# Moving the transposed row-max hand-off from `p_x` to `sc`, and running the query copy one batch ahead in the ScalarE order

A Trainium2 kernel in raw Bass, reviewed for correctness before it was run.

## The reference

~~~python
import numpy as np
import jax
import jax.numpy as jnp
def _softmax(x, axis=-1):
    return jax.nn.softmax(x, axis=axis)
def _gelu(x):
    return jax.nn.gelu(x, approximate=True)
def _silu(x):
    return jax.nn.silu(x)
def _sigmoid(x):
    return jax.nn.sigmoid(x)
def _layernorm(x, axis=-1, eps=1e-05):
    m = jnp.mean(x, axis=axis, keepdims=True)
    v = jnp.var(x, axis=axis, keepdims=True)
    return (x - m) / jnp.sqrt(v + eps)
def _scatter_add(tgt, idx, src, axis=0):
    return tgt.at[idx].add(src)
def _segment_sum(src, seg, n):
    return jax.ops.segment_sum(src, seg, n)
kernel_name = 'mk_xattn_seq_d1_seqx_r4_10e815'
def setup_inputs(seed: int=0):
    np.random.seed(seed)
    _w = jnp.asarray
    def _rec_inputs():
        import jax
        import jax.numpy as jnp
        _rk = jax.random.key(seed)
        x = -0.0002928 + 1 * jax.random.normal(jax.random.fold_in(_rk, 1), (32, 256, 256), jnp.float32)
        _lenS = 256 - jax.random.randint(jax.random.fold_in(_rk, 7), (32,), 0, max(1, 256 // 4) + 1, jnp.int32)
        _lenS2 = 256 - jax.random.randint(jax.random.fold_in(_rk, 8), (32,), 0, max(1, 256 // 4) + 1, jnp.int32)
        _ctx_1024P = jax.random.normal(jax.random.fold_in(_rk, 11), (32, 16, 256), jnp.float32)
        _ctx_1024c = jax.random.dirichlet(jax.random.fold_in(_rk, 511), 0.3 * jnp.ones((16,), jnp.float32), (32, 256))
        _ctx_1024t = jnp.einsum('bsk,bkd->bsd', _ctx_1024c, _ctx_1024P)
        _ctx_1024t = _ctx_1024t * jax.lax.rsqrt(jnp.mean(jnp.square(_ctx_1024t)) + 1e-12) * 0.953939
        ctx_1024 = -1.39393e-06 + 0.999914 * (_ctx_1024t + 0.3 * jax.random.normal(jax.random.fold_in(_rk, 611), (32, 256, 256), jnp.float32))
        _validS = jnp.arange(256)[None, :] < _lenS[:, None]
        _validS2 = jnp.arange(256)[None, :] < _lenS2[:, None]
        _causal = jnp.tril(jnp.ones((256, 256), dtype=bool))
        mask_BxSxS2_bk1 = jnp.broadcast_to(_validS2[:, None, :], (32, 256, 256))
        return (x, ctx_1024, mask_BxSxS2_bk1)
    x, ctx_1024, mask_BxSxS2_bk1 = _rec_inputs()
    def _L0_xattn_setup():
        import jax, jax.numpy as jnp
        import numpy as np
        B, S, D, H = (2, 512, 256, 16)
        HD = D // H
        EPS = 1e-05
        key = jax.random.key(seed)
        ks = jax.random.split(key, 9)
        q = jax.random.normal(ks[0], (B, S, D), dtype=jnp.float32)
        k = jax.random.normal(ks[1], (B, S, D), dtype=jnp.float32)
        v = jax.random.normal(ks[2], (B, S, D), dtype=jnp.float32)
        sc = 1.0 / np.sqrt(D)
        wq = jax.random.normal(ks[3], (D, D), dtype=jnp.float32) * sc
        wk = jax.random.normal(ks[4], (D, D), dtype=jnp.float32) * sc
        wv = jax.random.normal(ks[5], (D, D), dtype=jnp.float32) * sc
        wo = jax.random.normal(ks[6], (D, D), dtype=jnp.float32) * sc
        gamma = jnp.ones((D,), dtype=jnp.float32)
        beta = jnp.zeros((D,), dtype=jnp.float32)
        causal = ~jnp.tril(jnp.ones((S, S), dtype=bool))
        mask = jnp.broadcast_to(causal, (B, S, S))
        return {'q': q, 'k': k, 'v': v, 'wq': wq, 'wk': wk, 'wv': wv, 'wo': wo, 'gamma': gamma, 'beta': beta, 'mask': mask}
    _L0_xattn_all = _L0_xattn_setup()
    _L0_xattn_in = {k: v for k, v in _L0_xattn_all.items() if k in ('wq', 'wk', 'wv', 'wo', 'gamma', 'beta')}
    del _L0_xattn_all
    return {'x': x, 'ctx_1024': ctx_1024, 'mask_BxSxS2_bk1': mask_BxSxS2_bk1, 'L0_xattn_wq': _L0_xattn_in['wq'], 'L0_xattn_wk': _L0_xattn_in['wk'], 'L0_xattn_wv': _L0_xattn_in['wv'], 'L0_xattn_wo': _L0_xattn_in['wo'], 'L0_xattn_gamma': _L0_xattn_in['gamma'], 'L0_xattn_beta': _L0_xattn_in['beta']}
def reference(x, ctx_1024, mask_BxSxS2_bk1, L0_xattn_wq, L0_xattn_wk, L0_xattn_wv, L0_xattn_wo, L0_xattn_gamma, L0_xattn_beta):
    import jax
    import jax.numpy as jnp
    def _L0_xattn_ref(q, k, v, wq, wk, wv, wo, gamma, beta, mask):
        import jax, jax.numpy as jnp
        import numpy as np
        B, S, D, H = (2, 512, 256, 16)
        HD = D // H
        EPS = 1e-05
        Bq, Lq, _ = q.shape
        Lk = k.shape[1]
        qs = (q @ wq).reshape(Bq, Lq, H, HD).transpose(0, 2, 1, 3)
        ks_ = (k @ wk).reshape(Bq, Lk, H, HD).transpose(0, 2, 1, 3)
        vs = (v @ wv).reshape(Bq, Lk, H, HD).transpose(0, 2, 1, 3)
        scores = jnp.einsum('bhqd,bhkd->bhqk', qs, ks_) / jnp.sqrt(jnp.float32(HD))
        scores = jnp.where(mask[:, None, :, :], -jnp.inf, scores)
        attn_w = jax.nn.softmax(scores, axis=-1)
        attn = jnp.einsum('bhqk,bhkd->bhqd', attn_w, vs)
        attn = attn.transpose(0, 2, 1, 3).reshape(Bq, Lq, H * HD)
        out = attn @ wo + q
        mu = jnp.mean(out, axis=-1, keepdims=True)
        var = jnp.mean((out - mu) ** 2, axis=-1, keepdims=True)
        return (out - mu) / jnp.sqrt(var + EPS) * gamma + beta
    x = _L0_xattn_ref(x, ctx_1024, ctx_1024, L0_xattn_wq, L0_xattn_wk, L0_xattn_wv, L0_xattn_wo, L0_xattn_gamma, L0_xattn_beta, mask_BxSxS2_bk1)
    return x
_drawn_inputs = setup_inputs
def setup_inputs(seed=0):
    import zlib
    import numpy as np
    out = dict(_drawn_inputs(seed))
    spreads = {'L0_xattn_gamma': (1.0, 0.2), 'L0_xattn_beta': (0.0, 0.1)}
    factors = {}
    for name, (base, spread) in spreads.items():
        noise = np.random.default_rng([zlib.crc32(name.encode()), seed]).standard_normal(out[name].shape)
        drawn = base * np.exp(spread * noise) if base else spread * noise
        out[name] = jnp.asarray(drawn.astype(out[name].dtype))
    for name, factor in factors.items():
        out[name] = (out[name] * factor).astype(out[name].dtype)
    return out
~~~

## The kernel before

This version passed the check below.

Parts that the change does not touch are left out, as marked.

~~~python
import concourse.bass as bass
from concourse import mybir
from contextlib import ExitStack
F32 = mybir.dt.float32
F32R = mybir.dt.float32r
BF16 = mybir.dt.bfloat16
U8 = mybir.dt.uint8
U16 = mybir.dt.uint16
I32 = mybir.dt.int32
ACT = mybir.ActivationFunctionType
ALU = mybir.AluOpType
AX = mybir.AxisListType
P = 128
BIG = 2.0 ** 100
EPS = 1e-5
N_CONST = 15
UNROLL = 4
PEEL = 6
class Batch:
    def __init__(self, t, c):
        self.t, self.c = t, c
        self.n = c if isinstance(t, int) and t == 0 else t * UNROLL + c
        self.ring = c % UNROLL
        self.side = c % 2
        self.round = c // UNROLL if isinstance(t, int) else t + c // UNROLL
        self.turn = c // 2 if isinstance(t, int) else t * (UNROLL // 2) + c // 2
    def __add__(self, n):
        return Batch(self.t, self.c + n)
    def __sub__(self, n):
        return Batch(self.t, self.c - n)
    def from_(self, n):
        return self.c >= n
    def exists(self, batches):
        return not isinstance(self.t, int) or self.c < batches
def build(nc, x, ctx_in, mask, wq, wk, wv, wo, gamma, beta, out):
    B, S, D = x.shape
    SK = ctx_in.shape[1]
    H, HD = 16, 16
    SCALE = float(HD) ** -0.5
    QT = S // P
    DT = D // P
    BK = 64
    ALL = SK // BK
    HG = P // HD
    NG = H // HG
    NP = H // 2
    PQ = 32
    LOOKS = 4
    HH = HG // 2
    HALF = [slice(0, BK), slice(BK, P)]
    ctx = ExitStack()
    with ctx:
        def sb(name, shape, dt=F32):
            return ctx.enter_context(nc.sbuf_tensor(name, shape, dt))
        def pb(name, shape, dt=F32):
            return ctx.enter_context(nc.psum_tensor(name, shape, dt))
        def sem(name):
            return ctx.enter_context(nc.semaphore(name))
        ident = sb("ident", [P, P])
        ident_b = sb("ident_b", [P, P], BF16)
        head_rows = sb("head_rows", [P, HG])
# ... lines 62 to 80 left out
        cT = sb("cT", [P, DT, ALL * BK])
        q_mask = [[sb(f"q_mask{h}{n}", [P, ALL, NG, S], F32R) for n in range(2)] for h in range(2)]
        q_max = [[sb(f"q_max{h}{n}", [P, NG, S], F32R) for n in range(2)] for h in range(2)]
        q_rest = [[sb(f"q_rest{h}{n}", [P, NG, S], F32R) for n in range(2)] for h in range(2)]
        kT_hi = sb("kT_hi", [P, NG, ALL, BK], F32R)
# ... lines 86 to 90 left out
        all_max = sb("all_max", [P, QT * H])
        neg_max = sb("neg_max", [P, QT, 2, BK])
        probs = sb("probs", [P, NP, S])
        sums = sb("sums", [P, NG * S])
        recips = sb("recips", [P, NG * S])
# ... lines 96 to 110 left out
        one_block = sb("one_block", [1, 1], I32)
        sc = pb("sc", [P, NP * S])
        p_x = pb("p_x", [P, 512])
        p_q = pb("p_q", [P, 512])
        p_y = pb("p_y", [P, 512])
# ... lines 116 to 128 left out
        class Way:
            def __init__(self, name, blocks):
# ... lines 131 to 141 left out
                self.x_rounded = sem_("x_rounded")
                self.x_copied = sem_("x_copied")
                self.c_copied = sem_("c_copied")
                self.m_copied = sem_("m_copied")
# ... lines 146 to 152 left out
                self.q_rounded = sem_("q_rounded")
                self.q_copied = sem_("q_copied")
                self.q_rest = sem_("q_rest")
                self.v_copied = sem_("v_copied")
                self.max_mm = sem_("max_mm")
                self.max_red = sem_("max_red")
                self.all_max = sem_("all_max")
                self.neg_max = sem_("neg_max")
                self.max_turned = sem_("max_turned")
                self.max_copied = sem_("max_copied")
                self.score = [sem_(f"score{n}") for n in range(2)]
                self.exp = [sem_(f"exp{n}") for n in range(2)]
                self.sums = sem_("sums")
                self.pv = sem_("pv")
                self.sums_copied = sem_("sums_copied")
                self.pv_copied = sem_("pv_copied")
                self.recip = sem_("recip")
# ... lines 170 to 182 left out
            def leads(self, b):
                return self.PB == 1 or b.side == 0
            def tiles(self, b):
                return (b.n if self.PB == 1 else b.turn) + 1
            def tile(self, b):
                return b.ring * self.TILES // self.PB
            def blk(self, b, kb):
                return b.side if self.PB == 2 else kb
        last_block, all_blocks = Way("last", 1), Way("all", ALL)
        block = ctx.enter_context(nc.Block())
# ... lines 193 to 209 left out
        def _(sp):
# ... lines 211 to 219 left out
            def program(w):
                c_v = ctx_in.rearrange("(m n) (t p) d -> m n p t d", n=w.PB, p=P)
                def load_ctx(b):
                    if b.from_(UNROLL):
                        sp.wait_ge(w.c_turned, w.tiles(b) - UNROLL // w.PB)
                    for n in range(w.PB):
                        rows = HALF[n] if w.PB == 2 else slice(0, P)
                        sp.dma_start(c_in[rows, w.tile(b):w.tile(b) + w.TILES, :],
                                     c_v[bass.ds(w.tiles(b) - 1, 1), n, (BK if w.PB == 2 else 0):, w.K0 // P:, :]
                                     .squeeze(0)).then_inc(w.c_loaded[b.ring], 16)
                def store(b):
                    sp.wait_ge(w.y, b.n + 1)
                    sp.dma_start(o_v[bass.ds(b.n, 1), :, :, :].squeeze(0),
                                 y[b.side][:, :, :]).then_inc(w.stored[b.side], 16)
                def slot(i):
                    if w.leads(i):
# ... lines 236 to 248 left out
        def _(pool):
            made = [0]
            def step(ins):
                made[0] += 1
                ins.then_inc(s_const, 1)
                pool.wait_ge(s_const, made[0])
            step(pool.memset(ident[:, :], 0.0))
            step(pool.affine_select(out=ident[:, :], in_=ident[:, :], compare_op=ALU.not_equal, fill=1.0, base=0,
                                    pattern=[[-1, P]], channel_multiplier=1))
            step(pool.memset(head_rows[:, :], 1.0))
# ... lines 259 to 275 left out
            def program(w):
                KB = w.KB
                def spread(b, kT, to, copied, spread_):
                    pool.wait_ge(copied, w.tiles(b))
                    if b.from_(w.PB):
                        pool.wait_ge(w.exp[1], (b.n + 1 - w.PB) * KB)
                    for kb in range(KB):
                        n = w.blk(b, kb)
                        for half in range(2):
                            r, heads = HALF[half], slice(half * HH, (half + 1) * HH)
                            last = pool.tensor_tensor(
                                to[r, n, :, heads, :],
                                kT[r, :, n, :].bitcast(F32).unsqueeze(2).to_broadcast([BK, NG, HH, BK]),
                                head_rows[r, heads].unsqueeze(1).unsqueeze(3).to_broadcast([BK, NG, HH, BK]),
                                ALU.mult)
                            if half == 1:
# ... lines 292 to 304 left out
                def scales(b):
                    m = b.side
                    pool.wait_ge(w.var, b.n + 1)
                    if b.from_(2):
# ... lines 309 to 316 left out
                def affine(b):
                    m = b.side
                    pool.wait_ge(w.zn, b.n + 1)
                    pool.tensor_tensor(zg[:, :, :], zn[m][:, :, :],
                                       gamma_sb[:, :].unsqueeze(1).to_broadcast([P, QT, D]),
                                       ALU.mult).then_inc(w.zg, 1)
                    pool.wait_ge(w.zg, b.n + 1)
                    if b.from_(2):
                        pool.wait_ge(w.stored[m], b.turn * 16)
                    pool.tensor_tensor(y[m][:, :, :], zg[:, :, :],
                                       beta_sb[:, :].unsqueeze(1).to_broadcast([P, QT, D]),
                                       ALU.add).then_inc(w.y, 1)
                spread_hi(Batch(0, 0))
                spread_lo(Batch(0, 0))
                def slot(i):
                    more = (i + 1).exists(B)
                    if more:
                        spread_hi(i + 1)
                    if i.from_(3):
                        affine(i - 3)
                    if i.from_(1):
                        quotients(i - 1)
                    if more:
                        spread_lo(i + 1)
                    if i.from_(2):
# ... lines 342 to 346 left out
                    affine(Batch(0, b))
            take_way(pool, program)
        @block.scalar
        def _(act):
            m_v = mask.rearrange("b (p t) k -> p b t k", t=QT)
            for n in range(LOOKS):
                r = slice(n * B // LOOKS, (n + 1) * B // LOOKS)
                act.dma_start(m_in[:, r.start * QT:r.stop * QT, :].rearrange("p (b t) k -> p b t k", t=QT),
                              m_v[:, r, :, :]).then_inc(s_mask_in[n], 16)
            act.dma_start(gamma_sb[:, :], gamma.partition_broadcast(P)).then_inc(s_affine, 16)
            act.dma_start(beta_sb[:, :], beta.partition_broadcast(P)).then_inc(s_affine, 16)
            act.wait_ge(s_const, N_CONST)
            for half in range(2):
                r, heads = HALF[1 - half], slice(half * HH, (half + 1) * HH)
                for n in range(ALL):
                    act.activation(k_hi[r, n, :, heads, :],
                                   ident[r, r].unsqueeze(1).unsqueeze(2).to_broadcast([BK, NG, HH, BK]), ACT.Copy)
                    last = act.activation(k_lo[r, n, :, heads, :], head_of_key[r, :, :, :], ACT.Copy)
            last.then_inc(s_const_k, 1)
            for n in range(LOOKS):
                act.wait_ge(s_mask_in[n], 16)
            def program(w):
                KB = w.KB
                def mask_addend(b):
                    for t in range(QT):
                        last = act.activation(
                            mask_b[b.side][:, t, 0:KB, :, :],
                            m_in[:, bass.ds(b.n * QT + t, 1), w.K0:].squeeze(1).rearrange("p (k c) -> p k c", k=KB)
                            .unsqueeze(2).to_broadcast([P, KB, 2, BK]), ACT.Copy, scale=-BIG)
                    last.then_inc(w.mask, 1)
                def copies(b):
                    act.wait_ge(w.x_turned, b.n + 1)
                    if b.from_(1):
                        act.wait_ge(w.q_proj, b.n)
                    act.activation(x_hi[:, :, :], p_x[:, :].rearrange("p (t s) -> p t s", t=DT),
                                   ACT.Copy).then_inc(w.x_rounded, 1)
                    if w.leads(b):
                        act.wait_ge(w.c_turned, w.tiles(b))
                        act.activation(cT[:, :, 0:w.TILES * P],
                                       p_k[:, 0:DT * w.TILES * P].rearrange("p (t c) -> p t c", t=DT),
                                       ACT.Copy).then_inc(w.c_copied, 1)
                    act.wait_ge(w.m_turned, b.n + 1)
                    for half in range(2):
                        r = HALF[1 - half]
                        for g in range(NG):
                            last = act.activation(q_mask[half][b.side][r, 0:KB, g, :],
                                                  mask_ps[r, 0:KB * S].rearrange("p (k s) -> p k s", k=KB), ACT.Copy)
                    last.then_inc(w.m_copied, 1)
                def round_q(b):
                    act.wait_ge(w.q_proj, b.n + 1)
                    for half in range(2):
                        r = HALF[half]
                        for kb in range(KB):
                            last = act.activation(q_mask[half][b.side][r, kb, :, :],
                                                  p_q[r, :].rearrange("p (g s) -> p g s", g=NG), ACT.Copy)
                    last.then_inc(w.q_rounded, 1)
                def copy_q(b):
                    act.wait_ge(w.q_rounded, b.n + 1)
                    for half in range(2):
                        r = HALF[half]
                        last = act.activation(q_max[half][b.side][r, :, :],
                                              q_mask[half][b.side][r, 0, :, :].bitcast(F32), ACT.Copy)
                    last.then_inc(w.q_copied, 1)
                def max_rows(b):
                    act.wait_ge(w.max_turned, b.n + 1)
                    for half in range(2):
                        r = slice((1 - half) * BK, (1 - half) * BK + H)
                        last = act.activation(q_max[half][b.side][r, :, :],
                                              p_x[r, 0:S].unsqueeze(1).to_broadcast([H, NG, S]), ACT.Copy)
                    last.then_inc(w.max_copied, 1)
                def v_copies(b):
                    act.wait_ge(w.v_proj, w.tiles(b))
                    if w.PB == 2 and b.from_(4):
                        act.wait_ge(w.pv, b.n - 2)
                    for t in range(w.TILES):
                        for n in range(2):
                            to = b.ring + n if w.PB == 2 else b.side * ALL + 2 * t + n
                            for half in range(2):
                                last = act.activation(
                                    v_pair[HALF[half], to, :, half * HD:(half + 1) * HD],
                                    p_y[HALF[n], t * D:(t + 1) * D]
                                    .rearrange("p (j h d) -> p j h d", h=2, d=HD)[:, :, half, :], ACT.Copy)
                    last.then_inc(w.v_copied, 1)
                def exps(b, kb):
                    half = NP // 2
                    for a in range(2):
                        act.wait_ge(w.score[a], b.n * KB + (kb + 1))
                        act.activation(
                            probs[:, a * half:(a + 1) * half, :],
                            sc[:, a * half * S:(a + 1) * half * S].rearrange("p (j s) -> p j s", j=half),
                            ACT.Exp, scale=SCALE).then_inc(w.exp[a], 1)
                def attn_copies(b):
                    act.wait_ge(w.sums, b.n + 1)
                    if b.from_(1):
                        act.wait_ge(w.attn, b.n)
                    act.activation(sums[:, :], p_x[:, :], ACT.Copy).then_inc(w.sums_copied, 1)
                    act.wait_ge(w.pv, (b.n + 1) * KB)
                    act.activation(attn_raw[:, :], p_k[:, :], ACT.Copy).then_inc(w.pv_copied, 1)
                def normalise(b):
                    m = b.side
                    act.wait_ge(w.shift, b.n + 1)
                    if b.from_(2):
                        act.wait_ge(w.zg, b.n - 1)
                    for t in range(QT):
                        last = act.activation(zn[m][:, t, :], z[m][:, t, :], ACT.Identity, bias=shift[m][:, t:t + 1],
                                              scale=rstd[m][:, t:t + 1])
                    last.then_inc(w.zn, 1)
                mask_addend(Batch(0, 0))
                mask_addend(Batch(0, 1))
                copies(Batch(0, 0))
                round_q(Batch(0, 0))
                v_copies(Batch(0, 0))
                def slot(i):
                    more = (i + 1).exists(B)
                    if more:
                        copies(i + 1)
                    if i.from_(3):
                        normalise(i - 3)
                    max_rows(i)
                    copy_q(i)
                    if more:
                        round_q(i + 1)
                    exps(i, 0)
                    if (i + 2).exists(B):
                        mask_addend(i + 2)
                    if more and w.leads(i + 1):
                        v_copies(i + 1)
                    for kb in range(1, KB):
                        exps(i, kb)
                    attn_copies(i)
                slots(act, slot)
                for b in range(B - 3, B):
                    normalise(Batch(0, b))
            take_way(act, program)
        @block.vector
        def _(dve):
            dve.wait_ge(s_const, N_CONST)
            dve.tensor_copy(ident_b[:, :], ident[:, :])
            for n in range(2):
                for half in range(2):
                    r = HALF[1 - half]
                    dve.tensor_copy(q_max[half][n][r, :, :], zeros[r, :].rearrange("p (g s) -> p g s", g=NG))
                    dve.tensor_copy(q_rest[half][n][r, :, :],
                                    zeros[r, :].rearrange("p (g s) -> p g s", g=NG))
            last = dve.tensor_copy(neg_max[:, :, :, :], zeros[:, 0:QT * P].rearrange("p (q n c) -> p q n c", q=QT, n=2))
            last.then_inc(s_const_r, 1)
            for n in range(LOOKS):
                r = slice(n * B * QT // LOOKS, (n + 1) * B * QT // LOOKS)
                dve.wait_ge(s_mask_in[n], 16)
                dve.tensor_reduce(least[:, n:n + 1], m_in[:, r, 0:SK - BK].bitcast(U16), AX.XY,
                                  ALU.min).then_inc(s_look, 1)
            dve.wait_ge(s_weights, 64)
            dve.tensor_copy(wq_hi[:, :, :], wq_in[:, :, :]).then_inc(s_split, 1)
            dve.wait_ge(s_split, 1)
            dve.tensor_tensor(wq_lo[:, :, :], wq_in[:, :, :], wq_hi[:, :, :].bitcast(F32),
                              ALU.subtract).then_inc(s_split, 1)
            dve.wait_ge(s_look, LOOKS)
            dve.tensor_reduce(least_row[:, :], least[:, :], AX.X, ALU.min).then_inc(s_look, 1)
            dve.wait_ge(s_look_turned, 1)
            dve.tensor_reduce(least_all[:, :], p_q[0:1, 0:P], AX.X, ALU.min).then_inc(s_look, 1)
            dve.wait_ge(s_look, LOOKS + 2)
            dve.tensor_scalar(one_block[:, :], least_all[:, :], 257.0, None, ALU.is_ge).then_inc(s_one_block, 1)
            def program(w):
                KB = w.KB
                def k_copies(b):
                    dve.wait_ge(w.k_proj, w.tiles(b))
                    if b.from_(1):
                        dve.wait_ge(w.k_lo_spread, b.n * KB)
                    n = 2 * w.TILES
                    ps = p_k[:, 0:NG * n * BK].rearrange("p (g k c) -> p g k c", g=NG, k=n)
                    hi, lo = kT_hi[:, :, 0:n, :], kT_lo[:, :, 0:n, :]
                    dve.tensor_copy(hi, ps).then_inc(w.k_rounded, 1)
                    dve.wait_ge(w.k_rounded, w.tiles(b))
                    dve.tensor_tensor(lo, ps, hi.bitcast(F32), ALU.subtract).then_inc(w.k_copied, 1)
                def x_rest(b):
                    if b.from_(1):
                        dve.wait_ge(w.q_proj, b.n)
                    dve.wait_ge(w.x_rounded, b.n + 1)
                    dve.tensor_tensor(x_lo[:, :, :], p_x[:, :].rearrange("p (t s) -> p t s", t=DT),
                                      x_hi[:, :, :].bitcast(F32), ALU.subtract).then_inc(w.x_copied, 1)
                def q_rests(b):
                    dve.wait_ge(w.q_rounded, b.n + 1)
                    for half in range(2):
                        r = HALF[half]
                        last = dve.tensor_tensor(q_rest[half][b.side][r, :, :],
                                                 p_q[r, :].rearrange("p (g s) -> p g s", g=NG),
                                                 q_mask[half][b.side][r, 0, :, :].bitcast(F32), ALU.subtract)
                    last.then_inc(w.q_rest, 1)
                def maxima(b):
                    for kb in range(KB):
                        dve.wait_ge(w.max_mm, b.n * KB + (kb + 1))
                        dve.tensor_reduce(row_max[:, kb, :], sc[:, :].rearrange("p (r c) -> p r c", c=BK), AX.X,
                                          ALU.max).then_inc(w.max_red, 1)
                    dve.wait_ge(w.max_red, (b.n + 1) * KB)
                    if KB > 1:
                        dve.tensor_reduce(all_max[:, :], row_max[:, :, :].rearrange("p k r -> p r k"), AX.X,
                                          ALU.max).then_inc(w.all_max, 1)
                        dve.wait_ge(w.all_max, b.n + 1)
                    dve.tensor_scalar(neg_max[:, :, :, 0:H],
                                      (all_max[:, :] if KB > 1 else row_max[:, 0, :])
                                      .rearrange("p (q h) -> p q h", h=H).unsqueeze(2).to_broadcast([P, QT, 2, H]),
                                      -BIG / 2, -1.0, ALU.max, ALU.mult).then_inc(w.neg_max, 1)
                def residual(b):
                    dve.wait_ge(w.out_mm, b.n + 1)
                    if b.from_(2):
                        dve.wait_ge(w.zn, b.n - 1)
                    dve.tensor_tensor(z[b.side][:, :, :], p_y[:, :].rearrange("p (t d) -> p t d", t=QT),
                                      x_in[b.ring][:, :, :], ALU.add).then_inc(w.z, 1)
                def reciprocals(b, half):
                    c = slice(half * S, (half + 1) * S)
                    if half == 0:
                        dve.wait_ge(w.sums_copied, b.n + 1)
                        if b.from_(1):
                            dve.wait_ge(w.attn, b.n)
# ... lines 561 to 568 left out
                def statistics(b):
                    dve.wait_ge(w.z, b.n + 1)
                    for t in range(QT):
                        last = dve.bn_stats(stats[:, t, :], z[b.side][:, t, :])
                    last.then_inc(w.stats, 1)
                def variance_waits(b):
# ... lines 575 to 577 left out
                def variance(b):
                    m = b.side
                    for t in range(QT):
                        last = dve.bn_aggr(moments[m][:, t, :], stats[:, t, :])
# ... lines 582 to 588 left out
                def slot(i):
                    more = (i + 1).exists(B)
                    if more:
                        x_rest(i + 1)
                    if i.from_(1):
                        reciprocals(i - 1, 0)
                    if more and w.leads(i + 1):
                        k_copies(i + 1)
                    if i.from_(2):
# ... lines 598 to 602 left out
                    if i.from_(2):
                        variance(i - 2)
                    if more:
                        q_rests(i + 1)
                        maxima(i + 1)
# ... lines 608 to 618 left out
        def _(pe):
            pe.wait_ge(s_const, N_CONST)
            pe.wait_ge(s_const_r, 1)
            pe.wait_ge(s_look, LOOKS + 1)
            pe.transpose(p_q[0:1, 0:P], least_row[:, :], ident[:, :]).then_inc(s_look_turned, 1)
            pe.wait_ge(s_weights, 64)
            pe.wait_ge(s_split, 2)
            pe.wait_ge(s_const_k, 1)
            def program(w):
                KB, TK = w.KB, w.TILES * P
                def turn(b):
# ... lines 630 to 636 left out
                    if b.from_(2):
                        pe.wait_ge(w.sums_copied, b.n - 1)
                    for t in range(DT):
                        for q in range(QT):
                            last = pe.transpose(p_x[:, t * S + q * P:t * S + (q + 1) * P],
                                                x_in[n][:, q, t * P:(t + 1) * P], ident[:, :])
                    last.then_inc(w.x_turned, 1)
                    if w.leads(b):
                        if b.from_(2):
                            pe.wait_ge(w.pv_copied, b.n - 1)
                        for t in range(DT):
                            for k in range(w.TILES):
                                last = pe.transpose(p_k[:, t * TK + k * P:t * TK + (k + 1) * P],
                                                    c_in[:, w.tile(b) + k, t * P:(t + 1) * P], ident[:, :])
                        last.then_inc(w.c_turned, 1)
                    for kb in range(KB):
                        for q in range(QT):
                            last = pe.transpose(mask_ps[:, kb * S + q * P:kb * S + (q + 1) * P],
                                                mask_b[b.side][:, q, kb, :, :], ident_b[:, :])
                    last.then_inc(w.m_turned, 1)
                def project_k(b):
                    pe.wait_ge(w.c_copied, w.tiles(b))
                    for g in range(NG):
                        for t in range(DT):
                            last = pe.matmul(p_k[:, g * TK:(g + 1) * TK], wk_in[:, t, g * P:(g + 1) * P],
                                             cT[:, t, 0:TK], start=(t == 0), stop=(t == DT - 1))
                    last.then_inc(w.k_proj, 1)
                def project_q(b):
                    pe.wait_ge(w.m_copied, b.n + 1)
                    pe.wait_ge(w.x_copied, b.n + 1)
                    for g in range(NG):
                        parts = [(wl, xr, t) for wl, xr in ((wq_hi, x_hi), (wq_lo, x_hi), (wq_hi, x_lo))
                                 for t in range(DT)]
                        for n, (wl, xr, t) in enumerate(parts):
                            last = pe.matmul(p_q[:, g * S:(g + 1) * S], wl[:, t, g * P:(g + 1) * P], xr[:, t, :],
                                             start=(n == 0), stop=(n == len(parts) - 1))
                    last.then_inc(w.q_proj, 1)
                def project_v(b):
                    if b.from_(3):
                        pe.wait_ge(w.z, b.n - 2)
                    for k in range(w.TILES):
                        for t in range(DT):
                            last = pe.matmul(p_y[:, k * D:(k + 1) * D], cT[:, t, k * P:(k + 1) * P], wv_sb[:, t, :],
                                             start=(t == 0), stop=(t == DT - 1))
                    last.then_inc(w.v_proj, 1)
                def max_scores(b):
                    pe.wait_ge(w.m_copied, b.n + 1)
                    pe.wait_ge(w.q_rounded, b.n + 1)
                    pe.wait_ge(w.k_hi_spread, (b.n + 1) * KB)
                    if b.from_(1):
                        pe.wait_ge(w.exp[1], b.n * KB)
                    for kb in range(KB):
                        if kb:
                            pe.wait_ge(w.max_red, b.n * KB + kb)
                        n = w.blk(b, kb)
                        for q in range(QT):
                            for g in range(NG):
                                for half in range(2):
                                    c = (q * NG + g) * HG + half * HH
                                    last = pe.matmul(sc[:, c * BK:(c + HH) * BK],
                                                     q_mask[half][b.side][:, kb, g, q * P:(q + 1) * P],
                                                     k_hi[:, n, g, half * HH:(half + 1) * HH, :],
                                                     start=True, stop=True)
                        last.then_inc(w.max_mm, 1)
                def turn_max(b):
                    pe.wait_ge(w.neg_max, b.n + 1)
                    if (b + 1).exists(B):
                        pe.wait_ge(w.x_copied, b.n + 2)
                    else:
                        pe.wait_ge(w.sums_copied, B - 1)
                    for q in range(QT):
                        last = pe.transpose(p_x[:, q * P:(q + 1) * P], neg_max[:, q, :, :], ident[:, :])
                    last.then_inc(w.max_turned, 1)
                def scores(b, kb):
                    m, n = b.side, w.blk(b, kb)
                    if kb == 0:
                        pe.wait_ge(w.max_copied, b.n + 1)
                        pe.wait_ge(w.k_lo_spread, (b.n + 1) * KB)
                        pe.wait_ge(w.q_copied, b.n + 1)
                        pe.wait_ge(w.q_rest, b.n + 1)
                    else:
                        pe.wait_ge(w.exp[1], b.n * KB + kb)
                    for j in range(NP):
                        to = sc[:, j * S:(j + 1) * S]
                        g, c = j // (NP // NG), j % (NP // NG)
                        half = 2 * c // HH
                        hi, lo = (k[:, n, g, 2 * c:2 * c + 2, :] for k in (k_hi, k_lo))
                        pe.matmul(to, hi, q_mask[half][m][:, kb, g, :], start=True, stop=False)
                        pe.matmul(to, hi, q_rest[half][m][:, g, :], start=False, stop=False)
                        last = pe.matmul(to, lo, q_max[half][m][:, g, :], start=False, stop=True)
                        if j % (NP // 2) == NP // 2 - 1:
                            last.then_inc(w.score[j // (NP // 2)], 1)
                def weigh(b, kb):
                    if kb == 0:
                        pe.wait_ge(w.v_copied, w.tiles(b))
                        if (b + 1).exists(B):
                            if w.leads(b + 1):
                                pe.wait_ge(w.k_copied, w.tiles(b + 1))
                            elif b.from_(1):
                                pe.wait_ge(w.pv_copied, b.n)
                        else:
                            pe.wait_ge(w.pv_copied, B - 1)
                    v = b.ring if w.PB == 2 else b.side * ALL + kb
                    for g in range(NG):
                        pe.wait_ge(w.exp[g], b.n * KB + (kb + 1))
                        for to, left in ((p_x, None), (p_k, v_pair)):
                            for c in range(NP // NG):
                                j = g * (NP // NG) + c
                                last = pe.matmul(to[c * PQ:(c + 1) * PQ, g * S:(g + 1) * S],
                                                 ones_pair[:, :] if left is None else left[:, v, j, :],
                                                 probs[:, j, :], start=(kb == 0 and g == 0), stop=(kb == KB - 1),
                                                 skip_group_check=True)
                            if left is None and g == NG - 1 and kb == KB - 1:
                                last.then_inc(w.sums, 1)
                    last.then_inc(w.pv, 1)
                def out_project(b):
                    pe.wait_ge(w.attn, b.n + 1)
                    if (b + 2).exists(B):
                        pe.wait_ge(w.v_copied, w.tiles(b + 2))
                    for q in range(QT):
                        for g in range(NG):
                            last = pe.matmul(p_y[:, q * D:(q + 1) * D], attn[:, g * S + q * P:g * S + (q + 1) * P],
                                             wo_sb[:, g, :], start=(g == 0), stop=(g == NG - 1))
                    last.then_inc(w.out_mm, 1)
                def project(b):
                    project_k(b)
                    project_q(b)
                    project_v(b)
                turn(Batch(0, 0))
                project(Batch(0, 0))
                max_scores(Batch(0, 0))
                def slot(i):
                    more = (i + 1).exists(B)
                    if more:
                        turn(i + 1)
                    if i.from_(2):
                        out_project(i - 2)
                    if more and w.leads(i + 1):
                        project_k(i + 1)
                    turn_max(i)
                    if more:
                        project_q(i + 1)
                    scores(i, 0)
                    if more and w.leads(i + 1):
                        project_v(i + 1)
                    weigh(i, 0)
                    for kb in range(1, KB):
                        scores(i, kb)
                        weigh(i, kb)
                    if more:
                        max_scores(i + 1)
                slots(pe, slot)
                out_project(Batch(0, B - 2))
# ... lines 790 to 792 left out
_INS = ['x', 'ctx_1024', 'mask_BxSxS2_bk1', 'L0_xattn_wq', 'L0_xattn_wk', 'L0_xattn_wv', 'L0_xattn_wo',
        'L0_xattn_gamma', 'L0_xattn_beta']
def kernel(**inputs):
# ... lines 796 to 800 left out
    for name in _INS:
        a = np.ascontiguousarray(inputs[name])
        arrays[name] = a
        args.append(nc.dram_tensor(name, a.shape, mybir.dt.from_np(a.dtype), kind="ExternalInput").ap())
    shape = inputs['x'].shape
    out = nc.dram_tensor("out", shape, F32, kind="ExternalOutput").ap()
# ... lines 807 to 810 left out
~~~

## The change

The row maxima are now turned into the score buffer `sc`, which is idle between the max reduction and the real scores. `turn_max` therefore no longer waits for `p_x` to be released, and that wait moves to `weigh`, the next writer of `p_x`. On ScalarE, `max_rows` moves ahead of `normalise`. `copy_q` is split by half and run one batch early, one half before each of the two `exps` halves, which takes it off the path from row maxima to scores.

~~~diff
--- before.py
+++ after.py
@@ -399,21 +399,19 @@
                         for kb in range(KB):
                             last = act.activation(q_mask[half][b.side][r, kb, :, :],
                                                   p_q[r, :].rearrange("p (g s) -> p g s", g=NG), ACT.Copy)
                     last.then_inc(w.q_rounded, 1)
-                def copy_q(b):
+                def copy_q(b, half):
                     act.wait_ge(w.q_rounded, b.n + 1)
-                    for half in range(2):
-                        r = HALF[half]
-                        last = act.activation(q_max[half][b.side][r, :, :],
-                                              q_mask[half][b.side][r, 0, :, :].bitcast(F32), ACT.Copy)
-                    last.then_inc(w.q_copied, 1)
+                    r = HALF[half]
+                    act.activation(q_max[half][b.side][r, :, :], q_mask[half][b.side][r, 0, :, :].bitcast(F32),
+                                   ACT.Copy).then_inc(w.q_copied, 1)
                 def max_rows(b):
                     act.wait_ge(w.max_turned, b.n + 1)
                     for half in range(2):
                         r = slice((1 - half) * BK, (1 - half) * BK + H)
                         last = act.activation(q_max[half][b.side][r, :, :],
-                                              p_x[r, 0:S].unsqueeze(1).to_broadcast([H, NG, S]), ACT.Copy)
+                                              sc[r, 0:S].unsqueeze(1).to_broadcast([H, NG, S]), ACT.Copy)
                     last.then_inc(w.max_copied, 1)
                 def v_copies(b):
                     act.wait_ge(w.v_proj, w.tiles(b))
                     if w.PB == 2 and b.from_(4):
@@ -426,16 +424,15 @@
                                     v_pair[HALF[half], to, :, half * HD:(half + 1) * HD],
                                     p_y[HALF[n], t * D:(t + 1) * D]
                                     .rearrange("p (j h d) -> p j h d", h=2, d=HD)[:, :, half, :], ACT.Copy)
                     last.then_inc(w.v_copied, 1)
-                def exps(b, kb):
+                def exps(b, kb, a):
                     half = NP // 2
-                    for a in range(2):
-                        act.wait_ge(w.score[a], b.n * KB + (kb + 1))
-                        act.activation(
-                            probs[:, a * half:(a + 1) * half, :],
-                            sc[:, a * half * S:(a + 1) * half * S].rearrange("p (j s) -> p j s", j=half),
-                            ACT.Exp, scale=SCALE).then_inc(w.exp[a], 1)
+                    act.wait_ge(w.score[a], b.n * KB + (kb + 1))
+                    act.activation(
+                        probs[:, a * half:(a + 1) * half, :],
+                        sc[:, a * half * S:(a + 1) * half * S].rearrange("p (j s) -> p j s", j=half),
+                        ACT.Exp, scale=SCALE).then_inc(w.exp[a], 1)
                 def attn_copies(b):
                     act.wait_ge(w.sums, b.n + 1)
                     if b.from_(1):
                         act.wait_ge(w.attn, b.n)
@@ -454,26 +451,31 @@
                 mask_addend(Batch(0, 0))
                 mask_addend(Batch(0, 1))
                 copies(Batch(0, 0))
                 round_q(Batch(0, 0))
+                for half in range(2):
+                    copy_q(Batch(0, 0), half)
                 v_copies(Batch(0, 0))
                 def slot(i):
                     more = (i + 1).exists(B)
                     if more:
                         copies(i + 1)
+                    max_rows(i)
                     if i.from_(3):
                         normalise(i - 3)
-                    max_rows(i)
-                    copy_q(i)
                     if more:
                         round_q(i + 1)
-                    exps(i, 0)
+                    for a in range(2):
+                        if more:
+                            copy_q(i + 1, a)
+                        exps(i, 0, a)
                     if (i + 2).exists(B):
                         mask_addend(i + 2)
                     if more and w.leads(i + 1):
                         v_copies(i + 1)
                     for kb in range(1, KB):
-                        exps(i, kb)
+                        for a in range(2):
+                            exps(i, kb, a)
                     attn_copies(i)
                 slots(act, slot)
                 for b in range(B - 3, B):
                     normalise(Batch(0, b))
@@ -699,21 +701,17 @@
                                                      start=True, stop=True)
                         last.then_inc(w.max_mm, 1)
                 def turn_max(b):
                     pe.wait_ge(w.neg_max, b.n + 1)
-                    if (b + 1).exists(B):
-                        pe.wait_ge(w.x_copied, b.n + 2)
-                    else:
-                        pe.wait_ge(w.sums_copied, B - 1)
                     for q in range(QT):
-                        last = pe.transpose(p_x[:, q * P:(q + 1) * P], neg_max[:, q, :, :], ident[:, :])
+                        last = pe.transpose(sc[:, q * P:(q + 1) * P], neg_max[:, q, :, :], ident[:, :])
                     last.then_inc(w.max_turned, 1)
                 def scores(b, kb):
                     m, n = b.side, w.blk(b, kb)
                     if kb == 0:
                         pe.wait_ge(w.max_copied, b.n + 1)
                         pe.wait_ge(w.k_lo_spread, (b.n + 1) * KB)
-                        pe.wait_ge(w.q_copied, b.n + 1)
+                        pe.wait_ge(w.q_copied, 2 * b.n + 2)
                         pe.wait_ge(w.q_rest, b.n + 1)
                     else:
                         pe.wait_ge(w.exp[1], b.n * KB + kb)
                     for j in range(NP):
@@ -729,8 +727,9 @@
                 def weigh(b, kb):
                     if kb == 0:
                         pe.wait_ge(w.v_copied, w.tiles(b))
                         if (b + 1).exists(B):
+                            pe.wait_ge(w.x_copied, b.n + 2)
                             if w.leads(b + 1):
                                 pe.wait_ge(w.k_copied, w.tiles(b + 1))
                             elif b.from_(1):
                                 pe.wait_ge(w.pv_copied, b.n)
~~~

## The check

The check is the build for the chip, then a run in the instruction-level simulator with its race detector on. The run must end, and the outputs must be finite and agree with the reference within bounds. The ways it can end:

A. it passes
B. a data race: two accesses to the same memory (SBUF, PSUM or DRAM) that nothing orders, a PSUM bank conflict among them
C. a semaphore race: a wait that different increments can meet, or an increment or clear that is not ordered with a wait and can change what the wait sees
D. deadlock or hang: instructions wait on each other for ever, whether the build finds the cycle, the simulator stops, or the run times out
E. NaN or inf turns up in an output or on the way
F. wrong values: finite, but they differ from the reference by more than the check allows
G. a read of memory that was never written or still holds another tile's data, or an access out of bounds
H. the build refuses the kernel: no space, an operand or instruction that the hardware rules do not allow, or a check of the builder such as low-precision accumulation
I. the chip stops the program with an error

## The review, before the run

**`sc`, bank 0 (new use; deserves the least trust).** `turn_max(i)` writes `sc[:, 0:256]`, `max_rows(i)` reads it, and `scores(i, 0)` overwrites it.
- Earlier readers: VectorE's `maxima(i)` reads all of `sc`. `neg_max` is incremented only after `dve.wait_ge(w.max_red, (b.n + 1) * KB)`, and `turn_max` keeps `pe.wait_ge(w.neg_max, b.n + 1)`.
- The ScalarE `exps(i-1)` reads ended before `max_scores(i)`, which waits for `exp[1] >= i*KB`. `exp[0]` precedes it on the same in-order engine, as in the passing version.
- Hand-off: `max_rows` waits for `max_turned`, and `scores` waits for `max_copied`, incremented by the second half. Between them TensorE only runs `project_q` into `p_q`. `maxima(i+1)` needs `max_scores(i+1)`, which comes later. No two engines meet in the bank.
- Contents: two fp32 128×128 transposes fill rows 0..127, columns 0..255. Rows 0:16 and 64:80 hold the heads, as they did in `p_x`. Each `scores` group begins with `start=True`, so old written-bits do not matter.

**`p_x`.** It is written by `turn(i+1)`, read by `copies` and `x_rest`, then written by `weigh(i)` and read by `attn_copies(i)`.
- `weigh` now has `pe.wait_ge(w.x_copied, b.n + 2)`. `x_rest` itself waits for `x_rounded`, so both readers are covered. `project_q(i+1)` has already waited for the same value.
- Last batch: the explicit `sums_copied, B - 1` wait is gone. `weigh` still waits `pv_copied, B - 1`, and `attn_copies(B-2)` reads `p_x` before the instruction that increments `pv_copied`, so `p_x` is free.
- `turn(i+1)` still waits `sums_copied >= i`.

**`p_q`.** `project_q(i+1)` overwrites what `q_rests(i)` reads. `q_rests(i)` precedes `maxima(i)` on VectorE, and `turn_max(i)` still waits for `neg_max`, so the removed wait was not carrying this order.

**`q_max`, two sides.** `copy_q(i+1, half)` in slot i overwrites the side last read by `scores(i-1)`. ScalarE passed the `score[1] >= i*KB` wait in the final `exps` of slot i-1, after the last matmul of `scores(i-1)`.
- `copy_q` writes `HALF[half]`, while `max_rows` and VectorE's zero fill touch the other 64 partitions. Running earlier therefore cannot clobber either.
- `scores(i)` reads the other side while `copy_q(i+1)` writes.
- The source `q_mask[..., 0, ...]` is ready through `act.wait_ge(w.q_rounded, b.n + 1)`.

**`q_copied` counts.** There is one increment per half. The prologue gives 2 for batch 0, and slot i adds 2 for batch i+1, so batch b is complete at 2b+2, which is what `scores` awaits. Batch 31 needs 64 and slot 30 supplies it. The count may run ahead to 2i+3, which is harmless to a ≥ wait. Only ScalarE increments it.

**Deadlock.** `max_rows(i)` now precedes `normalise(i-3)`.
- Its chain is `turn_max(i)`, `neg_max(i)` from VectorE slot i-1, and the earlier TensorE work of slot i.
- `out_project(i-2)` needs `quotients(i-2)` in Pool slot i-1. That comes after `affine(i-4)`, which needs only `normalise(i-4)` from ScalarE slot i-1.
- `project_k(i+1)` needs `copies(i+1)`, which is still first in the ScalarE slot. Nothing in the chain needs `zn` of batch i-3.
- `copy_q(i+1, a)` ahead of `exps(i, 0, a)` waits only on `round_q(i+1)`, issued just before it. That needs `project_q(i+1)`, which precedes `scores(i, 0)` on TensorE.

**Other checks.**
- `exps(i, kb, a)` keeps its old waits and slices in both call sites. With `KB` = 4 the new `sc` use still lies wholly before `scores(i, 0)`.
- Dtypes and partition starts are unchanged (fp32 transpose; starts 0 and 64).
- Values are identical, so there is no numeric drift.
- `2 * b.n + 2` puts the integer on the left of a possibly symbolic value, whereas the visible code multiplies from the right. This is a small build risk.
- Omitted lines that also wait on `q_copied` would see doubled counts, but only `scores` has a visible reason to wait on it.

Chances: A 0.92, B 0.025, C 0.005, D 0.015, E 0.003, F 0.01, G 0.005, H 0.015, I 0.002.

Forecast: A

## The result

The version passed the check.

## Which parts matter

Each of these was run through the same check:

- the change without its part at lines 715 to 733 (from `pe.wait_ge(w.q_copied, b.n + 1)`) of the kernel before: passed the check

## Why

The change holds because every order it removed is still carried by another wait. Apart from the pass and the one run with a part left out, what follows is read from the code.

**`sc` between the maxima and the scores.** VectorE reads all of `sc` in `maxima(i)` and increments `neg_max` only after `dve.wait_ge(w.max_red, (b.n + 1) * KB)`. TensorE keeps `pe.wait_ge(w.neg_max, b.n + 1)` before the transposes into `sc`. ScalarE reads them after `act.wait_ge(w.max_turned, b.n + 1)`, and `scores` overwrites them after `pe.wait_ge(w.max_copied, b.n + 1)`. Only `project_q(i + 1)` lies between on TensorE, and it writes `p_q`. Had `max_rows` kept reading `p_x`, it would have copied transposed x (in the last batch, the sums of the batch before) in place of the maxima (not run).

**`p_x`.** The new `pe.wait_ge(w.x_copied, b.n + 2)` in `weigh(i)` repeats a wait that TensorE has already met. `project_q(i + 1)` comes earlier in the slot and waits `x_copied` at its own `b.n + 1`, which is i + 2. In the last batch, `pv_copied, B - 1` comes after the `sums_copied` activation that reads `p_x` on ScalarE.

**`q_copied`.** There are two increments per batch, two of them in the prologue, so batch b is complete at 2b + 2. Slot 30 brings the count to 64, which batch 31 needs. The order on ScalarE also changed: `copy_q(i)` now runs in slot i - 1, before `max_rows(i)`. The `max_copied` wait in `scores(i, 0)` therefore implies that both halves were issued earlier on the same engine. In the version before, `copy_q(i)` followed `max_rows(i)`, so its own wait was needed.

**The run with a part left out.** Without lines 715 to 733, `scores` waits `q_copied` only to `b.n + 1`, which is too low for the new count, and `weigh` has no `x_copied` wait. It passed. This agrees with both waits being covered elsewhere.

**`q_max`.** `copy_q(i + 1)` writes the side that `scores(i - 1)` read. ScalarE passed the final `score[1]` wait of batch i - 1 in slot i - 1. Copying two batches ahead would hit the side that `scores(i)` reads (not run). `copy_q` and `max_rows` write different 64-partition halves.

**Deadlock.** On ScalarE, `copy_q(i + 1, 0)` stands before `exps(i, 0, 0)`, and `copy_q(i + 1, 1)` after it. On TensorE, the `q_copied` wait stands before the matmuls that raise `score[0]`. Without the prologue copies, ScalarE would reach `exps(0, 0, 0)` with `q_copied` at 1. TensorE would wait for 2, while ScalarE would wait for `score[0]` from TensorE (not run).

**Not settled.** The input lengths leave at least 192 masked keys at the front of every row, so `one_block` comes out true. If `take_way`, whose lines are left out, chooses by that value, the pass exercised the single-block way and not the four-block way. No run removes the `neg_max`, `max_turned` or `max_copied` wait. Any gain in speed is unmeasured.

## On a chip

The PSUM page of the Trainium skill says that two engines in one bank and quadrant at once raise an error and damage data, so the new use of `sc` rests on chip on the `neg_max`, `max_turned` and `max_copied` waits read in the code. The run without the full `q_copied` count leans on a later ScalarE instruction's increment implying that an earlier one has finished. The changed kernel leans on the same for `p_x` in the last batch, through `pv_copied`. Nothing shown tests that on a chip, so the pass is no reason to drop the wait there.

## The review in hindsight

The forecast was right. The deciding step was to follow `sc` through its whole chain, `neg_max`, `max_turned`, `max_copied`, and to check that TensorE does only `project_q(i+1)` in between. The remark "`project_q(i+1)` has already waited for the same value" foretold half of what the run with a part left out agrees with.

The other half was missed. The section on `q_copied` rightly gives 2b+2 as the value that `scores` awaits. It does not notice that moving `copy_q` ahead of `max_rows` lets `max_copied` cover both halves. The two ScalarE slot orders, before and after, show it. This did not affect the forecast, but it left unsaid that another wait comes after the same copies.

One small statement is too strong: `affine(i-4)` does not need "only `normalise(i-4)`", since it also waits on `stored`. That wait concerns an older batch's store and does not change the conclusion. The remark on KB = 4 is reasoning from the code that this check may not have exercised.

## What to carry to other kernels

When a hand-off moves to another PSUM buffer, list the last reader before it, its own writer and reader, and the next writer, and find a wait for each of the three gaps. When a producer moves earlier on its engine, check again which later increments now cover it: here a threshold too low for the new count still passed in the simulator, which agrees with another wait being on an increment that the same engine makes after that work. That is no reason to leave the count too low. When one increment becomes two, redo the count from the prologue to the last batch. Check which runtime branch the inputs can reach before taking a pass as evidence for the others.
